# A change to a kernel

A Trainium2 kernel in raw Bass. Each change is traced through the code before it is run; then its result is given, and at the end why.

## The inputs

From the reference program:

~~~python
kernel_name = 'mk_adaln_d1_jaxref_r8_b7d60c'
_drawn_inputs = setup_inputs
def setup_inputs(seed: int=0):
    np.random.seed(seed)
    _w = jnp.asarray
    def _L0_attn_setup():
        import jax, jax.numpy as jnp
        import numpy as np
        B, T, HID = (1, 256, 256)
        H = 16
        D = HID // H
        EPS = 1e-05
        def _layer_norm(x, eps=1e-05):
            mu = jnp.mean(x, axis=-1, keepdims=True)
            var = jnp.mean((x - mu) ** 2, axis=-1, keepdims=True)
            return (x - mu) * jax.lax.rsqrt(var + eps)
        def _feature_map(x, gamma, beta):
            return _layer_norm(x * gamma + beta)
        key = jax.random.key(seed)
        ks = jax.random.split(key, 8)
        s = HID ** (-0.5)
        return {'hidden_states': jax.random.normal(ks[0], (B, T, HID), jnp.float32), 'Wq': jax.random.normal(ks[1], (HID, HID), jnp.float32) * s, 'Wk': jax.random.normal(ks[2], (HID, HID), jnp.float32) * s, 'Wv': jax.random.normal(ks[3], (HID, HID), jnp.float32) * s, 'Wo': jax.random.normal(ks[4], (HID, HID), jnp.float32) * s, 'gamma': 1.0 + 0.1 * jax.random.normal(ks[5], (D,), jnp.float32), 'beta': 0.1 * jax.random.normal(ks[6], (D,), jnp.float32)}
    _L0_attn_in = _L0_attn_setup()
    def _L0_ffn_setup():
        import jax, jax.numpy as jnp
        import numpy as np
        DIM_IN = 256
        DIM_HIDDEN = 1024
        key = jax.random.key(seed)
        k_x, k_g, k_u, k_d = jax.random.split(key, 4)
        s_in = 1.0 / np.sqrt(DIM_IN)
        s_hid = 1.0 / np.sqrt(DIM_HIDDEN)
        x = jax.random.normal(k_x, (4, 256, DIM_IN), dtype=jnp.float32)
        w_gate = jax.random.uniform(k_g, (DIM_HIDDEN, DIM_IN), jnp.float32, -s_in, s_in)
        w_up = jax.random.uniform(k_u, (DIM_HIDDEN, DIM_IN), jnp.float32, -s_in, s_in)
        w_down = jax.random.uniform(k_d, (DIM_IN, DIM_HIDDEN), jnp.float32, -s_hid, s_hid)
        return {'x': x, 'w_gate': w_gate, 'w_up': w_up, 'w_down': w_down}
    _L0_ffn_in = _L0_ffn_setup()
    _L0_c = _w((lambda *s: np.random.randn(*s).astype(np.float32) * 0.05)(4, 256))
    _L0_wmod = _w((lambda *s: np.random.randn(*s).astype(np.float32) * 0.05)(256, 6 * 256) * 256 ** (-0.5))
    _d = {'L0_attn_hidden_states': _L0_attn_in['hidden_states'], 'L0_attn_Wq': _L0_attn_in['Wq'], 'L0_attn_Wk': _L0_attn_in['Wk'], 'L0_attn_Wv': _L0_attn_in['Wv'], 'L0_attn_Wo': _L0_attn_in['Wo'], 'L0_attn_gamma': _L0_attn_in['gamma'], 'L0_attn_beta': _L0_attn_in['beta'], 'L0_ffn_w_gate': _L0_ffn_in['w_gate'], 'L0_ffn_w_up': _L0_ffn_in['w_up'], 'L0_ffn_w_down': _L0_ffn_in['w_down'], 'L0_c': _L0_c, 'L0_wmod': _L0_wmod}
    _x0 = _d['L0_attn_hidden_states']
    _d['L0_attn_hidden_states'] = jax.random.normal(jax.random.fold_in(jax.random.key(seed), 1), (4, 1024, 256), dtype=_x0.dtype)
    del _x0
    return _d
def setup_inputs(seed=0):
    import zlib
    import numpy as np
    out = dict(_drawn_inputs(seed))
    spreads = {}
    factors = {}
    for name, (base, spread) in spreads.items():
        noise = np.random.default_rng([zlib.crc32(name.encode()), seed]).standard_normal(out[name].shape)
        drawn = base * np.exp(spread * noise) if base else spread * noise
        out[name] = jnp.asarray(drawn.astype(out[name].dtype))
    for name, factor in factors.items():
        out[name] = (out[name] * factor).astype(out[name].dtype)
    return out
~~~

## The kernel

This version passes the check below. Parts that the changes do not touch are left out, as marked.

~~~python
import numpy as np
import concourse.bass as bass
from concourse import mybir
from concourse.alu_op_type import AluOpType as ALU
P = 128
BATCH, SEQ, HID = 4, 1024, 256
HEADS, D = 16, 16
FFN = 1024
LN_EPS = 1e-5
ATT_EPS = 1e-5
KT = HID // P
TILES = BATCH * SEQ // P
TPB = SEQ // P
R = D - 1
NF = R * (R + 1) // 2
PARTS = 3
DV = D + 1
PAIRS = HEADS // 2
HALF = HEADS // 2
MT = FFN // P
ST = 4
SUPERS = TILES // ST
# ... lines 23 to 51 left out
def wait(eng, sem, count):
    if isinstance(count, int) and count <= 0:
        return
    eng.wait_ge(sem, count)
def build(nc, x, w_q, w_k, w_v_t, w_o_t, gamma, beta, w_gate_t, w_up_t, w_down_t, c_t, w_mod, const32, const16, out):
# ... lines 57 to 59 left out
    ACT = mybir.ActivationFunctionType
    AX = mybir.AxisListType
    ctx = ExitStack()
    with ctx:
        def sb(name, shape, dt=F32):
            return ctx.enter_context(nc.sbuf_tensor(name, [P] + shape, dt))
        def ps(name, shape, dt=F32):
            return ctx.enter_context(nc.psum_tensor(name, [P] + shape, dt))
        def sem(name):
            return ctx.enter_context(nc.semaphore(name))
# ... lines 70 to 99 left out
        vp = sb("vp", [2, HEADS, PARTS, DV], BF16)
        qT, kT = sb("qT", [PAIRS, P], F16), sb("kT", [PAIRS, P], F16)
        fk, fk_hi, fk_lo = sb("fk", [HEADS, P]), sb("fk_hi", [HEADS, P], F16), sb("fk_lo", [HEADS, P], F16)
        at, at_hi, at_lo = sb("at", [HEADS, P]), sb("at_hi", [HEADS, P], F16), sb("at_lo", [HEADS, P], F16)
        fq, fq_hi, fq_lo = sb("fq", [HEADS, P]), sb("fq_hi", [HEADS, P], F16), sb("fq_lo", [HEADS, P], F16)
        state = sb("state", [HEADS, DV])
        ms_r, ms = sb("ms_r", [HEADS, DV]), sb("ms", [2, PARTS, HEADS, DV], BF16)
        den, rden, o_n = sb("den", [HEADS]), sb("rden", [HEADS]), sb("o_n", [HEADS, D])
        oT_hi, oT_lo = sb("oT_hi", [KT, P], F32R), sb("oT_lo", [KT, P], F32R)
        yg = sb("yg", [HID])
        h2_hi1, h2_lo1 = sb("h2_hi1", [KT, ST * P], F32R), sb("h2_lo1", [KT, ST * P], F32R)
        h2_hi = [wvo_hi[:, :, :, :].rearrange("p i k n -> p i (k n)"), h2_hi1[:, :, :]]
        h2_lo = [wvo_lo[:, :, :, :].rearrange("p i k n -> p i (k n)"), h2_lo1[:, :, :]]
        g_hi, g_lo = wqk_hi, wqk_lo
        w_in = fq[:, :, :].rearrange("p (i k a) n -> p i k (a n)", i=4, k=KT)
        gu, bet_bc = at[:, 0, :], at[:, 1, :]
        silu_cb = at[:, HALF:HEADS, :].rearrange("p (k b) n -> p k b n", k=KT)
        gtmp = [t[:, :, :].rearrange("p h n -> p (h n)") for t in (at, fq)]
        xn2 = raw[:, 0:ST * HID].rearrange("p (i n) -> p i n", i=ST)
        h2 = raw[:, ST * HID:2 * ST * HID].rearrange("p (k n) -> p k n", k=KT)
        sg = fq[:, 0:HALF, :].rearrange("p (k i) n -> p k (i n)", k=2)
        g = fq[:, HALF:HEADS, :].rearrange("p (k i) n -> p k (i n)", k=2)
        yb = fk[:, 0:HALF, :].rearrange("p (i k) n -> p i (k n)", i=ST)
        ob = fk[:, HALF:HEADS, :].rearrange("p (i k) n -> p i (k n)", i=ST)
        big = [ps("big0", [1024]), ps("big1", [1024])]
        acc = ps("acc", [2, 512])
# ... lines 126 to 136 left out
        names = ("xn", "xT", "hT", "h_hi", "h_split", "qk", "v", "sq",
                 "ss", "ra", "rs", "ry0", "rt0", "rt1", "ry", "qn", "q_hi", "k_hi", "q_lo", "k_lo", "v1", "vr1", "v2", "v3",
                 "qTp", "kTp", "qT", "kT", "fk0p", "fk1p", "fk0", "fk1", "fkh0", "fkh1", "fkl0", "fkl1",
                 "sc0p", "sc1p", "at0", "at1", "am0", "am1", "ath0", "ath1", "atl0", "atl1",
                 "fq0p", "fq1p", "fq0", "fq1", "fqh0", "fqh1", "fql0", "fql1", "intra0", "intra1", "accp0", "accp1", "sdp", "state",
# ... lines 142 to 149 left out
        def _(sp):
# ... lines 151 to 157 left out
            for b in range(BATCH):
                sp.dma_start(xs[:, TPB * b:TPB * (b + 1), :],
                             x[SEQ * b:SEQ * (b + 1), :].rearrange("(t p) d -> p t d", p=P)).then_inc(ld_x if b else ld_x0, 16)
                if b == 0:
                    for i, w in enumerate((w_q, w_k, w_v_t, w_o_t)):
                        sp.dma_start(w_in[:, i, :, :], w.rearrange("(k p) n -> p k n", p=P)).then_inc(
                            ld_qk if i < 2 else ld_vo, 16)
                    sp.dma_start(wmod[:, :, 2 * HID:], mod[:, :, 2 * HID:]).then_inc(ld_mod2, 16)
            sp.wait_ge(pr["mods"], 2)
# ... lines 167 to 170 left out
            with sp.Fori(0, SUPERS) as t:
                sp.wait_ge(fb["ob"], t + 1)
                sp.dma_start(out[bass.ds(t * ST * P, ST * P), :].rearrange("(t p) d -> p t d", p=P),
                             ob[:, :, :]).then_inc(fb["stored"], 16)
            sp.wait_ge(fb["stored"], 16 * SUPERS)
        def split_product(out_ap, a_hi, a_lo, b_hi, b_lo, ktiles, first=True, last=True):
            mm = None
            for k in range(ktiles):
                for i, (a, b) in enumerate(((a_hi, b_hi), (a_lo, b_hi), (a_hi, b_lo))):
                    mm = nc.tensor.matmul(out_ap, a(k), b(k), start=first and k == 0 and i == 0,
                                          stop=last and k == ktiles - 1 and i == 2, skip_group_check=True)
            return mm
        @block.tensor
        def _(pe):
            def modulations(params):
                for j, param in params:
                    for k in range(KT):
                        for i in range(KT):
                            o = (j * KT + k) * BATCH
                            mm = nc.tensor.matmul(big[0][:, o:o + BATCH],
                                                  wmod[:, i, param * HID + k * P:param * HID + (k + 1) * P],
                                                  silu_c[:, i, :], start=i == 0, stop=i == KT - 1)
                mm.then_inc(pr["mods"], 1)
# ... lines 194 to 206 left out
            def gate_rows():
# ... lines 208 to 210 left out
                for j, param in enumerate((2, 5)):
                    for b in range(BATCH):
                        dst = (big[1][:, b * HID:(b + 1) * HID] if j == 0 else
                               acc[:, b // 2, (b % 2) * HID:(b % 2 + 1) * HID])
                        for i in range(KT):
                            mm = nc.tensor.matmul(dst, silu_cb[:, i, b, :], wmod[:, i, param * HID:(param + 1) * HID],
                                                  start=i == 0, stop=i == KT - 1)
                    mm.then_inc(pr["gates"], 1)
            def x_transpose(n):
                pe.wait_ge(s["xn"], n + 1)
                for k in range(KT):
                    mm = nc.tensor.transpose(c0[:, k * P:(k + 1) * P], xn[:, k * P:(k + 1) * P], ident)
                mm.then_inc(s["xT"], 1)
            def project_qk(n):
                pe.wait_ge(s["h_hi"], n + 1)
                pe.wait_ge(s["h_split"], n + 1)
                nc.tensor.matmul(c0[:, :], bias_sel[:, :], bias_rows[:, :], start=True, stop=False, skip_group_check=True)
                split_product(c0[:, :], lambda k: h_hi[:, k, :], lambda k: h_lo[:, k, :],
                              lambda k: wqk_hi[:, k, :], lambda k: wqk_lo[:, k, :], KT, first=False).then_inc(s["qk"], 1)
            def project_v(n):
                pe.wait_ge(s["state"], n + 1)
                split_product(c2[:, 0:HID], lambda k: h_hi[:, k, :], lambda k: h_lo[:, k, :],
                              lambda k: wvo_hi[:, 0, k, :], lambda k: wvo_lo[:, 0, k, :], KT).then_inc(s["v"], 1)
            def by_parts(out_ap, hi, lo, parts, start, stop):
                for i, (a, p) in enumerate(((hi, 0), (hi, 1), (hi, 2), (lo, 0), (lo, 1))):
                    mm = nc.tensor.matmul(out_ap, a, parts(p), start=start and i == 0, stop=stop and i == 4,
                                          skip_group_check=True)
                return mm
            def o_transpose(n):
                pe.wait_ge(s["o_n"], n + 1)
                for k in range(KT):
                    mm = nc.tensor.transpose(acc[:, 0, k * P:(k + 1) * P],
                                             o_n[:, :, :].rearrange("p h d -> p (h d)")[:, k * P:(k + 1) * P], ident)
                mm.then_inc(s["oTp"], 1)
            def o_project(n):
                pe.wait_ge(s["oT_hi"], n + 1)
                pe.wait_ge(s["oT_lo"], n + 1)
                split_product(c1[:, 0:HID], lambda k: oT_hi[:, k, :], lambda k: oT_lo[:, k, :],
                              lambda k: wvo_hi[:, 1, k, :], lambda k: wvo_lo[:, 1, k, :], KT).then_inc(s["y"], 1)
            def slot(h):
                return (h % 2) * (HALF // 2) + h // 2
            def inside(n, b, i):
                pe.wait_ge(s["v3"], n + 1)
                pe.wait_ge(s[f"ath{i}"], n + 1)
                pe.wait_ge(s[f"atl{i}"], n + 1)
                for h in range(HALF):
                    a, c = i * HALF + slot(h), i * HALF + h
                    mm = by_parts(acc_h[:, c, :], at_hi[:, a, :], at_lo[:, a, :], lambda p: vp[:, b, c, p, :],
                                  c == 0, False)
                mm.then_inc(s[f"intra{i}"], 1)
            def before(n, b, i):
                pe.wait_ge(s["ms3"], n + 1)
                pe.wait_ge(s[f"fqh{i}"], n + 1)
                pe.wait_ge(s[f"fql{i}"], n + 1)
                for h in range(HALF):
                    a, c = i * HALF + slot(h), i * HALF + h
                    mm = by_parts(acc_h[:, c, :], fq_hi[:, a, :], fq_lo[:, a, :], lambda p: ms[:, b, p, c, :], False, True)
                mm.then_inc(s[f"accp{i}"], 1)
            def state_part(n, b):
                pe.wait_ge(s["v3"], n + 1)
                pe.wait_ge(s["msr"], n + 1)
                for i in range(2):
                    pe.wait_ge(s[f"fkh{i}"], n + 1)
                    pe.wait_ge(s[f"fkl{i}"], n + 1)
                    for h in range(i * HALF, (i + 1) * HALF):
                        mm = by_parts(c2_h[:, h, :], fk_hi[:, h, :], fk_lo[:, h, :], lambda p: vp[:, b, h, p, :], True, True)
                mm.then_inc(s["sdp"], 1)
            def key_features(n, i):
                wait(pe, s[f"fqh{i}"], n)
                for j in range(PAIRS // 2):
                    mm = nc.tensor.matmul(big[i][:, j * 2 * P:(j + 1) * 2 * P], kT[:, i * PAIRS // 2 + j, :], uk,
                                          start=True, stop=True)
                mm.then_inc(s[f"fk{i}p"], 1)
            def scores(n, i):
                pe.wait_ge(s[f"fkh{i}"], n + 1)
                for h in range(HALF):
                    j, e = i * PAIRS // 2 + h // 2, 64 * (h % 2)
                    mm = nc.tensor.matmul(big[i][:, slot(h) * P:(slot(h) + 1) * P], kT[e:e + 64, j, :],
                                          qT[e:e + 64, j, :], start=True, stop=True)
                mm.then_inc(s[f"sc{i}p"], 1)
            def query_features(n, i):
                pe.wait_ge(s[f"at{i}"], n + 1)
                for e in range(2):
                    mm = nc.tensor.matmul(big[i][:, e * 512:(e + 1) * 512], uq[64 * e:64 * e + 64, :],
                                          qT[64 * e:64 * e + 64, i * PAIRS // 2:(i + 1) * PAIRS // 2, :],
                                          start=True, stop=True)
                mm.then_inc(s[f"fq{i}p"], 1)
            def step(n, b, front, back, back2):
                wait(pe, s["yg"], n - 2)
                for c, x16, part, done in ((c0, q16, "q_lo", "qTp"), (c1, k16, "k_lo", "kTp")):
                    pe.wait_ge(s[part], n + 1)
                    for j in range(PAIRS):
                        mm = nc.tensor.transpose(c[:, :].bitcast(F16)[:, j * P:(j + 1) * P],
                                                 x16[:, :, :, :].rearrange("p h r d -> p (h r d)")[:, j * P:(j + 1) * P],
                                                 ident16)
                    mm.then_inc(s[done], 1)
                if isinstance(n, int) and n == 0:
                    pe.wait_ge(pr["g1"], 1)
                    pe.wait_ge(pr["modt"], 4)
                if back2:
                    o_transpose(n - 2)
                project_v(n)
                pe.wait_ge(s["kT"], n + 1)
                key_features(n, 0)
                pe.wait_ge(s["qT"], n + 1)
                if front:
                    x_transpose(n + 1)
                else:
                    h2_transpose(0)
                if back:
                    wait(pe, s["oT_lo"], n - 1)
                    inside(n - 1, 1 - b, 0)
                key_features(n, 1)
                if back2:
                    o_project(n - 2)
                if front:
                    project_qk(n + 1)
                if back:
                    inside(n - 1, 1 - b, 1)
                scores(n, 0)
                pe.wait_ge(s["vr1"], n + 1)
                nc.tensor.matmul(c2[:, 0:HEADS * DV], mix, state[:, :, :].rearrange("p h d -> p (h d)"),
                                 start=True, stop=True).then_inc(s["msp"], 1)
                scores(n, 1)
                if back:
                    before(n - 1, 1 - b, 0)
                query_features(n, 0)
                if back:
                    before(n - 1, 1 - b, 1)
                query_features(n, 1)
                if front:
                    state_part(n, b)
            wg = [w[:, 0, :].rearrange("p (k n) -> p k n", k=KT) for w in (wf_hi, wf_lo)]
            wu = [w[:, 1, :].rearrange("p (k n) -> p k n", k=KT) for w in (wf_hi, wf_lo)]
            wd = [w[:, 2, :].rearrange("p (m n) -> p m n", m=MT) for w in (wf_hi, wf_lo)]
            def h2_transpose(t):
                pe.wait_ge(fb["xn2"], t + 1)
                first = isinstance(t, int) and t == 0
                for k, c in enumerate((c0, c0 if first else c1)):
                    if first and k == 1:
                        pe.wait_ge(fb["h2"], 1)
                    for i in range(ST):
                        mm = nc.tensor.transpose(c[:, i * P:(i + 1) * P], xn2[:, i, k * P:(k + 1) * P], ident)
                    mm.then_inc(fb["hTp"], 1)
            def gate_up(t, m, buf):
                b = big[m % 2]
                if isinstance(t, int) and t == 0:
                    wait(pe, fb["g"], m - 1)
                else:
                    pe.wait_ge(fb["g"], t * MT + m - 1)
                cols = slice(m * P, (m + 1) * P)
                for w, o, done in ((wg, 0, "gate"), (wu, 512, "up")):
                    split_product(b[:, o:o + 512], lambda k: w[0][:, k, cols], lambda k: w[1][:, k, cols],
                                  lambda k: h2_hi[buf][:, k, :], lambda k: h2_lo[buf][:, k, :], KT).then_inc(fb[done], 1)
            def down(t, m):
                pe.wait_ge(fb["ghi"], t * MT + m + 1)
                pe.wait_ge(fb["glo"], t * MT + m + 1)
                if m == 0:
                    wait(pe, fb["yb"], t)
                for i in range(ST):
                    tok = slice(i * P, (i + 1) * P)
                    mm = split_product(acc[:, i // 2, (i % 2) * HID:(i % 2 + 1) * HID],
                                       lambda k: g_hi[:, m % 2, tok], lambda k: g_lo[:, m % 2, tok],
                                       lambda k: wd[0][:, m, :], lambda k: wd[1][:, m, :], 1,
                                       first=m == 0 and i % 2 == 0, last=m == MT - 1)
                if m == MT - 1:
                    mm.then_inc(fb["down"], 1)
                return mm
            def super_tile(t, buf, last):
                pe.wait_ge(fb["h2hi"], t + 1)
                pe.wait_ge(fb["h2lo"], t + 1)
                for m in range(MT):
                    gate_up(t, m, buf)
                    if m > 0:
                        down(t, m - 1)
                    else:
                        down(t - 1, MT - 1)
                    if m == 3 and not last:
                        h2_transpose(t + 1)
            x_transpose(0)
            pe.wait_ge(pr["wqkhi"], 1)
            pe.wait_ge(pr["wqklo"], 1)
            pe.wait_ge(pr["rows"], 3)
            pe.wait_ge(pr["sel"], 1)
            project_qk(0)
            pe.wait_ge(pr["modt"], 2)
            pe.wait_ge(ld_mod2, 16)
# ... lines 398 to 428 left out
            for m in range(3, MT):
                gate_up(0, m, 1)
                down(0, m - 1)
                if m == 3:
                    pe.wait_ge(s["yg"], TILES)
                    h2_transpose(1)
            with pe.Fori(0, SUPERS // 2 - 1) as u:
                super_tile(u * 2 + 1, 0, False)
# ... lines 437 to 440 left out
        def _(act):
            act.wait_ge(ld_small, 80)
            nc.scalar.activation(silu_c[:, :, :], silu_c[:, :, :], ACT.Silu).then_inc(pr["siluc"], 1)
            act.preload_act_table(ACT.Sqrt)
            def roots(time, first, last):
                act.wait_ge(nr["ae"], time)
                nc.scalar.activation(nb[:, first:last], na[:, first:last], ACT.Sqrt).then_inc(nr["s"], 1)
            def modulate(n):
                act.wait_ge(s["xT"], n + 1)
                wait(act, s["h_split"], n)
                for k in range(KT):
                    a = nc.scalar.activation(hT[:, k, :], c0[:, k * P:(k + 1) * P], ACT.Identity,
                                             scale=modt[:, 0, k, bass.ds(n, 1)], bias=modt[:, 1, k, bass.ds(n, 1)])
                a.then_inc(s["hT"], 1)
            def head_squares(n):
                act.wait_ge(s["qk"], n + 1)
                wait(act, s["q_lo"], n)
                wait(act, s["k_lo"], n)
                nc.scalar.activation(sq[:, :, :].rearrange("p h d -> p (h d)"), c0[:, :], ACT.Square).then_inc(s["sq"], 1)
            def head_roots(n):
                act.wait_ge(s["ra"], n + 1)
                wait(act, s["ry0"], n)
                nc.scalar.activation(rs[:, :], ra[:, :], ACT.Sqrt).then_inc(s["rs"], 1)
            def o_hi(n):
                act.wait_ge(s["oTp"], n + 1)
                wait(act, s["y"], n)
                nc.scalar.activation(oT_hi[:, :, :].rearrange("p k n -> p (k n)"), acc[:, 0, 0:HID],
                                     ACT.Copy).then_inc(s["oT_hi"], 1)
            def flat(t, i, w=P):
                return t[:, i * HALF:(i + 1) * HALF, 0:w]
            def key_features(n, i):
                src = big[i][:, :].rearrange("p (h n) -> p h n", h=HALF)[:, :, 0:NF]
                act.wait_ge(s[f"fk{i}p"], n + 1)
                wait(act, s[f"fkl{i}"], n)
                nc.scalar.activation(flat(fk, i, NF), src, ACT.Square).then_inc(s[f"fk{i}"], 1)
                wait(act, s["sdp"], n)
                nc.scalar.activation(flat(fk_hi, i, NF), src, ACT.Square).then_inc(s[f"fkh{i}"], 1)
            def query_features(n, i):
                src = big[i][:, :].rearrange("p (h n) -> p h n", h=HALF)
                act.wait_ge(s[f"fq{i}p"], n + 1)
                wait(act, s[f"fql{i}"], n)
                nc.scalar.activation(flat(fq, i), src, ACT.Square).then_inc(s[f"fq{i}"], 1)
                wait(act, s[f"accp{i}"], n)
                nc.scalar.activation(flat(fq_hi, i), src, ACT.Square).then_inc(s[f"fqh{i}"], 1)
            def weights(n, i):
                act.wait_ge(s[f"sc{i}p"], n + 1)
                if isinstance(n, int) and n == 0:
                    act.wait_ge(pr["gfin"], 1)
                wait(act, s[f"atl{i}"], n)
                nc.scalar.activation(flat(at, i), big[i][:, :].rearrange("p (h n) -> p h n", h=HALF),
                                     ACT.Square).then_inc(s[f"at{i}"], 1)
            def weights_hi(n, i):
                act.wait_ge(s[f"am{i}"], n + 1)
                wait(act, s[f"intra{i}"], n)
                nc.scalar.activation(flat(at_hi, i), flat(at, i), ACT.Copy).then_inc(s[f"ath{i}"], 1)
            def modulate2(t):
                wait(act, fb["h2lo"], t)
                first = isinstance(t, int) and t == 0
                for k, c in enumerate((c0, c0 if first else c1)):
                    act.wait_ge(fb["hTp"], t * 2 + k + 1)
                    nc.scalar.activation(h2[:, k, :], c[:, :], ACT.Identity, scale=modt[:, 2, k, bass.ds(t * ST, 1)],
                                         bias=modt[:, 3, k, bass.ds(t * ST, 1)]).then_inc(fb["h2"], 1)
            def silu(t, m):
                act.wait_ge(fb["gate"], t * MT + m + 1)
                if isinstance(t, int) and t == 0:
                    wait(act, fb["g"], m - 1)
                else:
                    act.wait_ge(fb["g"], t * MT + m - 1)
                nc.scalar.activation(sg[:, m % 2, :], big[m % 2][:, 0:512], ACT.Silu).then_inc(fb["sg"], 1)
            def super_tile(t, last):
                for m in range(MT):
                    silu(t, m)
                    if m == 3 and not last:
                        modulate2(t + 1)
            def step(n, b, front, back, back2):
                act.wait_ge(s["kTp"], n + 1)
                nc.scalar.activation(kT[:, :, :].rearrange("p j n -> p (j n)"), c1[:, :].bitcast(F16),
                                     ACT.Copy).then_inc(s["kT"], 1)
                if back2:
                    o_hi(n - 2)
                act.wait_ge(s["v"], n + 1)
                wait(act, s["intra1"], n - 1)
                wait(act, s["sdp"], n - 1)
                nc.scalar.activation(vp[:, b, :, 0, 0:D], c2[:, 0:HID].rearrange("p (h d) -> p h d", d=D),
                                     ACT.Copy).then_inc(s["v1"], 1)
                if front:
                    modulate(n + 1)
                else:
                    modulate2(0)
                key_features(n, 0)
                key_features(n, 1)
                if front:
                    head_squares(n + 1)
                weights(n, 0)
                if front:
                    head_roots(n + 1)
                weights(n, 1)
                query_features(n, 0)
                query_features(n, 1)
                if not front:
                    o_hi(n - 1)
                weights_hi(n, 0)
                weights_hi(n, 1)
            roots(1, 0, TPB)
            act.wait_ge(pr["wqk"], 1)
            nc.scalar.activation(wqk_hi[:, :, :].rearrange("p k n -> p (k n)"), big[1][:, :], ACT.Copy).then_inc(pr["wqkhi"], 1)
            act.wait_ge(ld_vo, 32)
            nc.scalar.activation(wvo_hi[:, :, :, :], w_in[:, 2:4, :, :], ACT.Copy).then_inc(pr["wvohi"], 1)
            act.wait_ge(pr["modt"], 2)
            modulate(0)
            head_squares(0)
            head_roots(0)
            act.wait_ge(pr["wvolo"], 1)
            for j in range(2):
                if j == 1:
                    roots(2, TPB, TILES)
                act.wait_ge(pr["gates"], j + 1)
                src = big[1][:, :] if j == 0 else acc[:, :, :].rearrange("p a n -> p (a n)")
                nc.scalar.activation(gtmp[1][:, j * BATCH * HID:(j + 1) * BATCH * HID], src, ACT.Abs).then_inc(pr["gabs"], 1)
            for n in range(4):
                step(n, n % 2, True, n > 0, n > 1)
                if n < 3:
                    act.wait_ge(ld_ffn, 16 * (n + 1))
                    nc.scalar.activation(wf_hi[:, n, :], raw, ACT.Copy).then_inc(fb["wfh"], 1)
            with act.Fori(2, TILES // 2 - 1) as u:
                step(u * 2, 0, True, True, True)
                step(u * 2 + 1, 1, True, True, True)
            step(TILES - 2, 0, True, True, True)
            roots(3, 0, TILES - ST)
            step(TILES - 1, 1, False, True, True)
            act.preload_act_table(ACT.Silu)
            act.wait_ge(s["fql0"], TILES)
            silu(0, 0)
            silu(0, 1)
            o_hi(TILES - 1)
            silu(0, 2)
            silu(0, 3)
            modulate2(1)
            silu(0, 4)
            act.preload_act_table(ACT.Sqrt)
            roots(4, TILES - ST, TILES)
            act.preload_act_table(ACT.Silu)
            for m in range(5, MT):
                silu(0, m)
            with act.Fori(0, SUPERS // 2 - 1) as u:
                super_tile(u * 2 + 1, False)
                super_tile(u * 2 + 2, False)
            super_tile(SUPERS - 1, True)
        @block.vector
        def _(dve):
            tt, ts, cp = nc.vector.tensor_tensor, nc.vector.tensor_scalar, nc.vector.tensor_copy
            nc.vector.memset(vp[:, :, :, :, :], 0.0).then_inc(pr["vp0"], 1)
            nc.vector.memset(bias_rows[:, :], 0.0).then_inc(pr["rows0"], 1)
            nc.vector.memset(bias_sel[:, :], 0.0).then_inc(pr["sel0"], 1)
            nc.vector.memset(keep[:, :], 1.0).then_inc(pr["keep0"], 1)
            nc.vector.memset(state[:, :, :], 0.0).then_inc(s["state"], 1)
            dve.wait_ge(pr["keep0"], 1)
            nc.vector.memset(vp[:, :, :, 0, D:DV], 1.0).then_inc(pr["vp"], 1)
            for r in range(3):
                a = nc.vector.memset(bias_sel[32 * r:32 * r + 1, :], 1.0)
            a.then_inc(pr["sel"], 1)
            nc.vector.memset(keep[:, 0:TILES:TPB], 0.0).then_inc(pr["keep"], 1)
            nc.vector.memset(fk_hi[:, :, NF:P], 0.0)
            nc.vector.memset(fk_lo[:, :, NF:P], 0.0).then_inc(pr["fkpad"], 1)
            dve.wait_ge(ld_small, 80)
            ts(gu, helmert, gam[:, 0:1], None, ALU.mult).then_inc(pr["gu"], 1)
            ts(bet_bc, ident, 0.0, bet[:, 0:1], ALU.mult, ALU.add).then_inc(pr["betbc"], 1)
            dve.wait_ge(pr["bias"], 1)
            b_full = acc[:, 0, 0:P]
            cp(bias_p[:, 0, :], b_full).then_inc(pr["bp1"], 1)
            dve.wait_ge(pr["bp1"], 1)
            tt(bias_r[:, :], b_full, bias_p[:, 0, :], ALU.subtract).then_inc(pr["br1"], 1)
            dve.wait_ge(pr["br1"], 1)
            cp(bias_p[:, 1, :], bias_r[:, :]).then_inc(pr["bp2"], 1)
# ... lines 615 to 622 left out
            def stats(first, last):
                for t in range(first, last):
                    nc.vector.bn_stats(bn[:, t, :], xs[:, t, :]).then_inc(pr["bn"], 1)
            def modulation_rows(first, last):
                dve.wait_ge(pr["mods"], last // 2)
                for j in range(first, last):
                    src = big[0][:, j * KT * BATCH:(j + 1) * KT * BATCH].rearrange("p (k b) -> p k b", k=KT)
                    for k in range(KT):
                        a = ts(modt[:, j, k, :].rearrange("p (b t) -> p b t", b=BATCH),
                               src[:, k, :].unsqueeze(2).broadcast_to([P, BATCH, TPB]), 1.0 if j % 2 == 0 else 0.0, None,
                               ALU.add)
                    a.then_inc(pr["modt"], 1)
            def norms(time, first, last):
                m_e, v_e, m_o, v_o = (bn[:, first:last, i] for i in (1, 2, 4, 5))
                a, b, d, mu, r = (x[:, first:last] for x in (na, nb, nd, mean, rstd))
                tt(d, m_e, m_o, ALU.add).then_inc(nr["m"], 1)
                dve.wait_ge(nr["m"], time)
                ts(mu, d, 0.5, None, ALU.mult).then_inc(nr["mean"], 1)
                tt(a, v_e, v_o, ALU.add).then_inc(nr["v"], 1)
                dve.wait_ge(nr["mean"], time)
                tt(d, m_e, m_o, ALU.subtract).then_inc(nr["d"], 1)
                dve.wait_ge(nr["d"], time)
                nc.vector.scalar_tensor_tensor(r, d, 0.25, d, ALU.mult, ALU.mult).then_inc(nr["d2"], 1)
                dve.wait_ge(nr["v"], time)
                dve.wait_ge(nr["d2"], time)
                nc.vector.scalar_tensor_tensor(d, a, 1.0 / HID, r, ALU.mult, ALU.add).then_inc(nr["a"], 1)
                dve.wait_ge(nr["a"], time)
                ts(a, d, LN_EPS, None, ALU.add).then_inc(nr["ae"], 1)
                dve.wait_ge(nr["s"], time)
                nc.vector.reciprocal(d, b).then_inc(nr["y"], 1)
                dve.wait_ge(nr["y"], time)
                nc.vector.scalar_tensor_tensor(b, d, -0.5, d, ALU.mult, ALU.mult).then_inc(nr["t"], 1)
                dve.wait_ge(nr["t"], time)
                tt(r, b, a, ALU.mult).then_inc(nr["u"], 1)
                dve.wait_ge(nr["u"], time)
                nc.vector.scalar_tensor_tensor(r, r, 1.5, d, ALU.add, ALU.mult).then_inc(nr["r"], 1)
                dve.wait_ge(nr["r"], time)
            def row(n):
                return xs[:, bass.ds(n, 1), :].rearrange("p a d -> p (a d)")
            def layer_norm(n):
                wait(dve, s["xT"], n)
                ts(xn[:, :], row(n), mean[:, bass.ds(n, 1)], rstd[:, bass.ds(n, 1)],
                   ALU.subtract, ALU.mult).then_inc(s["xn"], 1)
            def split_h(n):
                dve.wait_ge(s["hT"], n + 1)
                wait(dve, s["v"], n)
                cp(h_hi[:, :, :], hT[:, :, :]).then_inc(s["h_hi"], 1)
                dve.wait_ge(s["h_hi"], n + 1)
                tt(h_lo[:, :, :], hT[:, :, :], h_hi[:, :, :].bitcast(F32), ALU.subtract).then_inc(s["h_split"], 1)
            def head_sums(n):
                dve.wait_ge(s["sq"], n + 1)
                nc.vector.tensor_reduce(rt[:, :], sq[:, :, :], axis=AX.X, op=ALU.add).then_inc(s["ss"], 1)
                dve.wait_ge(s["ss"], n + 1)
                ts(ra[:, :], rt[:, :], 1.0 / D, LN_EPS, ALU.mult, ALU.add).then_inc(s["ra"], 1)
            def head_norms(n, ms_of=None, b=0):
                part = [ms[:, b, i, :, :].rearrange("p h d -> p (h d)") for i in range(PARTS)]
                rest = ms_r[:, :, :].rearrange("p h d -> p (h d)")
                m = ms_of
                if n is not None:
                    dve.wait_ge(s["rs"], n + 1)
                    nc.vector.reciprocal(ry[:, :], rs[:, :]).then_inc(s["ry0"], 1)
                if m is not None:
                    dve.wait_ge(s["msp"], m + 1)
                    wait(dve, s["accp1"], m - 1)
                    ts(part[0], c2[:, 0:HEADS * DV], keep[:, bass.ds(m, 1)], None, ALU.mult).then_inc(s["ms1"], 1)
                if n is not None:
                    dve.wait_ge(s["ry0"], n + 1)
                    nc.vector.scalar_tensor_tensor(rt[:, :], ry[:, :], -0.5, ry[:, :], ALU.mult,
                                                   ALU.mult).then_inc(s["rt0"], 1)
                if m is not None:
                    dve.wait_ge(s["ms1"], m + 1)
                    nc.vector.scalar_tensor_tensor(rest, c2[:, 0:HEADS * DV], keep[:, bass.ds(m, 1)], part[0],
                                                   ALU.mult, ALU.subtract).then_inc(s["msr"], 1)
                if n is not None:
                    dve.wait_ge(s["rt0"], n + 1)
                    tt(rt[:, :], rt[:, :], ra[:, :], ALU.mult).then_inc(s["rt1"], 1)
                if m is not None:
                    dve.wait_ge(s["msr"], m + 1)
                    cp(part[1], rest).then_inc(s["ms2"], 1)
                if n is not None:
                    dve.wait_ge(s["rt1"], n + 1)
                    nc.vector.scalar_tensor_tensor(rt[:, :], rt[:, :], 1.5, ry[:, :], ALU.add, ALU.mult).then_inc(s["ry"], 1)
                if m is not None:
                    dve.wait_ge(s["ms2"], m + 1)
                    tt(part[2], rest, part[1], ALU.subtract).then_inc(s["ms3"], 1)
                if n is not None:
                    dve.wait_ge(s["ry"], n + 1)
                    tt(qn[:, :, :], c0[:, :].rearrange("p (h d) -> p h d", d=D),
                       rt[:, :].unsqueeze(2).broadcast_to([P, 2 * HEADS, D]), ALU.mult).then_inc(s["qn"], 1)
                    dve.wait_ge(s["qn"], n + 1)
                    wait(dve, s["qTp"], n)
                    wait(dve, s["kTp"], n)
                    cp(q16[:, :, 0:2, :], qn[:, 0:HEADS, :].unsqueeze(2).broadcast_to([P, HEADS, 2, D])).then_inc(s["q_hi"], 1)
                    cp(k16[:, :, 0:4:2, :], qn[:, HEADS:, :].unsqueeze(2).broadcast_to([P, HEADS, 2, D])).then_inc(s["k_hi"], 1)
            def split_v(n, b):
                dve.wait_ge(s["v1"], n + 1)
                wait(dve, s["v3"], n)
                tt(v_r1[:, :, :], c2[:, 0:HID].rearrange("p (h d) -> p h d", d=D), vp[:, b, :, 0, 0:D],
                   ALU.subtract).then_inc(s["vr1"], 1)
                dve.wait_ge(s["vr1"], n + 1)
                cp(vp[:, b, :, 1, 0:D], v_r1[:, :, :]).then_inc(s["v2"], 1)
            def update_state(n):
                dve.wait_ge(s["sdp"], n + 1)
                nc.vector.scalar_tensor_tensor(state[:, :, :].rearrange("p h d -> p (h d)"),
                                               state[:, :, :].rearrange("p h d -> p (h d)"), keep[:, bass.ds(n, 1)],
                                               c2[:, 0:HEADS * DV], ALU.mult, ALU.add).then_inc(s["state"], 1)
            def normalize(n):
                dve.wait_ge(s["accp1"], n + 1)
                ts(den[:, :], acc_h[:, :, D], D * ATT_EPS, None, ALU.add).then_inc(s["den"], 1)
                dve.wait_ge(s["den"], n + 1)
                nc.vector.reciprocal(rden[:, :], den[:, :]).then_inc(s["rden"], 1)
                dve.wait_ge(s["rden"], n + 1)
                tt(o_n[:, :, :], acc_h[:, :, 0:D], rden[:, :].unsqueeze(2).broadcast_to([P, HEADS, D]),
                   ALU.mult).then_inc(s["o_n"], 1)
            def o_lo(n):
                dve.wait_ge(s["oT_hi"], n + 1)
                tt(oT_lo[:, :, :].rearrange("p k n -> p (k n)"), acc[:, 0, 0:HID],
                   oT_hi[:, :, :].rearrange("p k n -> p (k n)").bitcast(F32), ALU.subtract).then_inc(s["oT_lo"], 1)
            def gate_y(n):
                dve.wait_ge(s["y"], n + 1)
                wait(dve, s["x1"], n)
                tt(yg[:, :], c1[:, 0:HID], gates[:, 0, bass.ds(n // TPB, 1), :].rearrange("p a d -> p (a d)"),
                   ALU.mult).then_inc(s["yg"], 1)
            def stats2(n):
                dve.wait_ge(s["x1"], n + 1)
                nc.vector.bn_stats(bn[:, bass.ds(n, 1), :].rearrange("p a d -> p (a d)"), row(n)).then_inc(s["bn2"], 1)
            def low(name, n, i, w=P):
                full, hi, lo = {"fk": (fk, fk_hi, fk_lo), "at": (at, at_hi, at_lo), "fq": (fq, fq_hi, fq_lo)}[name]
                hs = slice(i * HALF, (i + 1) * HALF)
                dve.wait_ge(s[f"{name}h{i}"], n + 1)
                tt(lo[:, hs, 0:w], full[:, hs, 0:w], hi[:, hs, 0:w], ALU.subtract).then_inc(s[f"{name}l{i}"], 1)
            def layer_norm2(t):
                wait(dve, fb["hTp"], t * 2)
                for i in range(ST):
                    a = ts(xn2[:, i, :], row(t * ST + i), mean[:, bass.ds(t * ST + i, 1)],
                           rstd[:, bass.ds(t * ST + i, 1)], ALU.subtract, ALU.mult)
                a.then_inc(fb["xn2"], 1)
            def split_h2(t, buf):
                dve.wait_ge(fb["h2"], t * 2 + 2)
                cp(h2_hi[buf], h2[:, :, :]).then_inc(fb["h2hi"], 1)
                dve.wait_ge(fb["h2hi"], t + 1)
                tt(h2_lo[buf], h2[:, :, :], h2_hi[buf].bitcast(F32), ALU.subtract).then_inc(fb["h2lo"], 1)
            def finish(t):
                dve.wait_ge(fb["down"], t + 1)
                wait(dve, fb["ob"], t)
                for i in range(ST):
                    a = tt(yb[:, i, :], acc[:, i // 2, (i % 2) * HID:(i % 2 + 1) * HID],
                           gates[:, 1, bass.ds(t // (TPB // ST), 1), :].rearrange("p a d -> p (a d)"), ALU.mult)
                a.then_inc(fb["yb"], 1)
            def gated(t, m):
                i = m % 2
                dve.wait_ge(fb["sg"], t * MT + m + 1)
                dve.wait_ge(fb["up"], t * MT + m + 1)
                tt(g[:, i, :], big[i][:, 512:1024], sg[:, i, :], ALU.mult).then_inc(fb["g"], 1)
                dve.wait_ge(fb["g"], t * MT + m + 1)
                cp(g_hi[:, i, :], g[:, i, :]).then_inc(fb["ghi"], 1)
                dve.wait_ge(fb["ghi"], t * MT + m + 1)
                tt(g_lo[:, i, :], g[:, i, :], g_hi[:, i, :].bitcast(F32), ALU.subtract).then_inc(fb["glo"], 1)
            def super_tile(t, buf, last):
                for m in range(MT):
                    gated(t, m)
                    if m == 0:
                        finish(t - 1)
                    if m == 1 and not last:
                        layer_norm2(t + 1)
                    if m == 4 and not last:
                        split_h2(t + 1, 1 - buf)
            def step(n, b, front, back, back2):
                dve.wait_ge(s["qTp"], n + 1)
                cp(qT[:, :, :].rearrange("p j n -> p (j n)"), c0[:, :].bitcast(F16)).then_inc(s["qT"], 1)
                if back:
                    low("at", n - 1, 1)
                if back2:
                    o_lo(n - 2)
                split_v(n, b)
                if front:
                    split_h(n + 1)
                else:
                    split_h2(0, 1)
                low("fk", n, 0, NF)
                if front:
                    head_sums(n + 1)
                if back2:
                    gate_y(n - 2)
                low("fk", n, 1, NF)
                head_norms(n + 1 if front else None, n, b)
                if back:
                    normalize(n - 1)
                if front:
                    update_state(n)
                low("fq", n, 0)
                if not front:
                    o_lo(n - 1)
                low("at", n, 0)
                if front and not (isinstance(n, int) and n == TILES - 2):
                    layer_norm(n + 2)
                if back2:
                    stats2(n - 2)
            dve.wait_ge(pr["vp"], 1)
            dve.wait_ge(pr["fkpad"], 1)
            dve.wait_ge(pr["keep"], 1)
            dve.wait_ge(ld_x0, 16)
            stats(0, TPB)
            modulation_rows(0, 2)
            dve.wait_ge(pr["bn"], TPB)
            norms(1, 0, TPB)
            layer_norm(0)
            dve.wait_ge(pr["wqkhi"], 1)
            tt(wqk_lo[:, :, :].rearrange("p k n -> p (k n)"), big[1][:, :],
               wqk_hi[:, :, :].rearrange("p k n -> p (k n)").bitcast(F32), ALU.subtract).then_inc(pr["wqklo"], 1)
            split_h(0)
            dve.wait_ge(pr["wvohi"], 1)
            tt(wvo_lo[:, :, :, :], w_in[:, 2:4, :, :], wvo_hi[:, :, :, :].bitcast(F32), ALU.subtract).then_inc(pr["wvolo"], 1)
            head_sums(0)
            head_norms(0)
            layer_norm(1)
            dve.wait_ge(ld_x, 16 * (BATCH - 1))
            stats(TPB, TILES)
            dve.wait_ge(pr["bn"], TILES)
            norms(2, TPB, TILES)
            modulation_rows(2, 4)
            for j in range(2):
                dve.wait_ge(pr["gabs"], j + 1)
                src = big[1][:, :] if j == 0 else acc[:, :, :].rearrange("p a n -> p (a n)")
                cols = slice(j * BATCH * HID, (j + 1) * BATCH * HID)
                a = ts(gtmp[0][:, cols], src, 0.0, 2.0, ALU.is_ge, ALU.mult)
            a.then_inc(pr["g1"], 1)
            b = ts(gtmp[1], gtmp[1], 0.25, None, ALU.max)
            b.then_inc(pr["g2"], 1)
            dve.wait_ge(pr["g1"], 1)
            dve.wait_ge(pr["g2"], 1)
            nc.vector.scalar_tensor_tensor(gates[:, :, :, :].rearrange("p j b n -> p (j b n)"), gtmp[0], -1.0,
                                           gtmp[1], ALU.add, ALU.mult).then_inc(pr["gfin"], 1)
            dve.wait_ge(pr["gfin"], 1)
            for n in range(4):
                step(n, n % 2, True, n > 0, n > 1)
            with dve.Fori(2, TILES // 2 - 1) as u:
                step(u * 2, 0, True, True, True)
                step(u * 2 + 1, 1, True, True, True)
            step(TILES - 2, 0, True, True, True)
            norms(3, 0, TILES - ST)
            layer_norm2(0)
            step(TILES - 1, 1, False, True, True)
            low("at", TILES - 1, 1)
            dve.wait_ge(s["fql1"], TILES)
            gate_y(TILES - 2)
            gated(0, 0)
            stats2(TILES - 2)
            gated(0, 1)
            normalize(TILES - 1)
            o_lo(TILES - 1)
            layer_norm2(1)
            gate_y(TILES - 1)
            dve.wait_ge(fb["down0"], 1)
            gated(0, 2)
            stats2(TILES - 1)
            gated(0, 3)
            gated(0, 4)
            split_h2(1, 0)
            norms(4, TILES - ST, TILES)
            for m in range(5, MT):
                gated(0, m)
            with dve.Fori(0, SUPERS // 2 - 1) as u:
                super_tile(u * 2 + 1, 0, False)
                super_tile(u * 2 + 2, 1, False)
            super_tile(SUPERS - 1, 0, True)
            finish(SUPERS - 1)
        @block.gpsimd
        def _(pool):
            nc.gpsimd.memset(tick[:, :], 0.0).then_inc(pr["tick"], 1)
            pool.wait_ge(pr["tick"], 1)
            def low_parts(n):
                pool.wait_ge(s["q_hi"], n + 1)
                nc.gpsimd.tensor_tensor(q16[:, :, 2:4, :], qn[:, 0:HEADS, :].unsqueeze(2).broadcast_to([P, HEADS, 2, D]),
                                        q16[:, :, 0:2, :], ALU.subtract).then_inc(s["q_lo"], 1)
                pool.wait_ge(s["k_hi"], n + 1)
                nc.gpsimd.tensor_tensor(k16[:, :, 1:4:2, :], qn[:, HEADS:, :].unsqueeze(2).broadcast_to([P, HEADS, 2, D]),
                                        k16[:, :, 0:4:2, :], ALU.subtract).then_inc(s["k_lo"], 1)
            def mask(n):
                for i in range(2):
                    a = at[:, i * HALF:(i + 1) * HALF, :]
                    pool.wait_ge(s[f"at{i}"], n + 1)
                    nc.gpsimd.tensor_tensor(tick[:, 2 + i:3 + i], tick[:, 0:1], tick[:, 1:2], ALU.add).then_inc(pr["tick"], 1)
                    nc.gpsimd.affine_select(out=a, in_=a, pattern=[[0, HALF], [1, P]], compare_op=ALU.is_ge, fill=0.0,
                                            base=0, channel_multiplier=-1).then_inc(s[f"am{i}"], 1)
            def residual(n):
                pool.wait_ge(s["yg"], n + 1)
                x1 = xs[:, bass.ds(n, 1), :].rearrange("p a d -> p (a d)")
                nc.gpsimd.tensor_tensor(x1, x1, yg[:, :], ALU.add).then_inc(s["x1"], 1)
            def third_v(n, b):
                pool.wait_ge(s["v2"], n + 1)
                nc.gpsimd.tensor_tensor(vp[:, b, :, 2, 0:D], v_r1[:, :, :], vp[:, b, :, 1, 0:D], ALU.subtract).then_inc(s["v3"], 1)
            def low_fq1(n):
                pool.wait_ge(s["fqh1"], n + 1)
                hs = slice(HALF, HEADS)
                nc.gpsimd.tensor_tensor(fq_lo[:, hs, :], fq[:, hs, :], fq_hi[:, hs, :], ALU.subtract).then_inc(s["fql1"], 1)
            def step(n, b, front, back, back2):
                third_v(n, b)
                mask(n)
                if back2:
                    residual(n - 2)
                if front:
                    low_parts(n + 1)
                low_fq1(n)
# ... lines 927 to 940 left out
            def finish(t):
                pool.wait_ge(fb["yb"], t + 1)
                wait(pool, fb["stored"], t * 16)
                nc.gpsimd.tensor_tensor(ob[:, :, :], xs[:, bass.ds(t * ST, ST), :], yb[:, :, :], ALU.add).then_inc(fb["ob"], 1)
            finish(0)
            with pool.Fori(1, SUPERS) as t:
                finish(t)
def kernel(L0_attn_hidden_states, L0_attn_Wq, L0_attn_Wk, L0_attn_Wv, L0_attn_Wo, L0_attn_gamma, L0_attn_beta,
# ... lines 949 to 953 left out
    arrays = {
# ... lines 955 to 959 left out
        "in_gamma": _np.tile(_np.asarray(L0_attn_gamma), P // D).reshape(P, 1),
        "in_beta": _np.tile(_np.asarray(L0_attn_beta), P // D).reshape(P, 1),
# ... lines 962 to 971 left out
    args = [nc.dram_tensor(k, a.shape, mybir.dt.from_np(a.dtype), kind="ExternalInput").ap() for k, a in arrays.items()]
    out = nc.dram_tensor("out", (BATCH * SEQ, HID), mybir.dt.float32, kind="ExternalOutput").ap()
# ... lines 974 to 977 left out
~~~

## The check

Each version is built for the chip and then run in the instruction-level simulator with its race detector on. The run must end, and the outputs must be finite and agree with the reference within bounds. A version can fail by a data race, a semaphore race, a deadlock, NaN or inf, wrong values, a read of memory that it has not written, or a refusal by the build. The simulator fills memory that was never written with NaN and refuses most reads of bytes that still belong to an earlier tile.

## Change 1, to the kernel above

~~~diff
--- before.py
+++ after.py
@@ -304,34 +304,35 @@
                                                  x16[:, :, :, :].rearrange("p h r d -> p (h r d)")[:, j * P:(j + 1) * P],
                                                  ident16)
                     mm.then_inc(s[done], 1)
+                if front:
+                    pe.wait_ge(s["qT"], n + 1)
+                    x_transpose(n + 1)
                 if isinstance(n, int) and n == 0:
                     pe.wait_ge(pr["g1"], 1)
                     pe.wait_ge(pr["modt"], 4)
                 if back2:
                     o_transpose(n - 2)
-                project_v(n)
                 pe.wait_ge(s["kT"], n + 1)
                 key_features(n, 0)
-                pe.wait_ge(s["qT"], n + 1)
+                project_v(n)
+                key_features(n, 1)
                 if front:
-                    x_transpose(n + 1)
-                else:
-                    h2_transpose(0)
+                    project_qk(n + 1)
                 if back:
                     wait(pe, s["oT_lo"], n - 1)
                     inside(n - 1, 1 - b, 0)
-                key_features(n, 1)
                 if back2:
                     o_project(n - 2)
-                if front:
-                    project_qk(n + 1)
                 if back:
                     inside(n - 1, 1 - b, 1)
+                pe.wait_ge(s["qT"], n + 1)
                 scores(n, 0)
                 pe.wait_ge(s["vr1"], n + 1)
                 nc.tensor.matmul(c2[:, 0:HEADS * DV], mix, state[:, :, :].rearrange("p h d -> p (h d)"),
                                  start=True, stop=True).then_inc(s["msp"], 1)
                 scores(n, 1)
+                if not front:
+                    h2_transpose(0)
                 if back:
                     before(n - 1, 1 - b, 0)
                 query_features(n, 0)
@@ -516,18 +517,16 @@
                 act.wait_ge(s["kTp"], n + 1)
                 nc.scalar.activation(kT[:, :, :].rearrange("p j n -> p (j n)"), c1[:, :].bitcast(F16),
                                      ACT.Copy).then_inc(s["kT"], 1)
+                if front:
+                    modulate(n + 1)
                 if back2:
                     o_hi(n - 2)
+                key_features(n, 0)
                 act.wait_ge(s["v"], n + 1)
                 wait(act, s["intra1"], n - 1)
                 wait(act, s["sdp"], n - 1)
                 nc.scalar.activation(vp[:, b, :, 0, 0:D], c2[:, 0:HID].rearrange("p (h d) -> p h d", d=D),
                                      ACT.Copy).then_inc(s["v1"], 1)
-                if front:
-                    modulate(n + 1)
-                else:
-                    modulate2(0)
-                key_features(n, 0)
                 key_features(n, 1)
                 if front:
                     head_squares(n + 1)
@@ -535,6 +534,9 @@
                 if front:
                     head_roots(n + 1)
                 weights(n, 1)
+                if not front:
+                    roots(3, 0, TILES - ST)
+                    modulate2(0)
                 query_features(n, 0)
                 query_features(n, 1)
                 if not front:
@@ -566,7 +568,6 @@
                 step(u * 2, 0, True, True, True)
                 step(u * 2 + 1, 1, True, True, True)
             step(TILES - 2, 0, True, True, True)
-            roots(3, 0, TILES - ST)
             step(TILES - 1, 1, False, True, True)
             act.preload_act_table(ACT.Silu)
             act.wait_ge(s["fql0"], TILES)
@@ -791,29 +792,31 @@
                 dve.wait_ge(s["qTp"], n + 1)
                 cp(qT[:, :, :].rearrange("p j n -> p (j n)"), c0[:, :].bitcast(F16)).then_inc(s["qT"], 1)
                 if back:
+                    low("at", n - 1, 0)
                     low("at", n - 1, 1)
                 if back2:
                     o_lo(n - 2)
-                split_v(n, b)
                 if front:
                     split_h(n + 1)
-                else:
-                    split_h2(0, 1)
                 low("fk", n, 0, NF)
+                split_v(n, b)
                 if front:
                     head_sums(n + 1)
                 if back2:
                     gate_y(n - 2)
                 low("fk", n, 1, NF)
                 head_norms(n + 1 if front else None, n, b)
+                if not front:
+                    norms(3, 0, TILES - ST)
+                    layer_norm2(0)
+                    split_h2(0, 1)
                 if back:
                     normalize(n - 1)
+                low("fq", n, 0)
                 if front:
                     update_state(n)
-                low("fq", n, 0)
                 if not front:
                     o_lo(n - 1)
-                low("at", n, 0)
                 if front and not (isinstance(n, int) and n == TILES - 2):
                     layer_norm(n + 2)
                 if back2:
@@ -860,9 +863,8 @@
                 step(u * 2, 0, True, True, True)
                 step(u * 2 + 1, 1, True, True, True)
             step(TILES - 2, 0, True, True, True)
-            norms(3, 0, TILES - ST)
-            layer_norm2(0)
             step(TILES - 1, 1, False, True, True)
+            low("at", TILES - 1, 0)
             low("at", TILES - 1, 1)
             dve.wait_ge(s["fql1"], TILES)
             gate_y(TILES - 2)
~~~

### Trace

**Step 1. Hunks in order.**
- PE step: `x_transpose(n + 1)` with the `qT` wait moves ahead of the `g1`/`modt` wait (c0). `project_v(n)` moves behind `key_features(n, 0)` (c2, big[0]). `key_features(n, 1)` and `project_qk(n + 1)` move ahead of `inside(n - 1, 1 - b, 0)` (big[1], c0, acc). The `qT` wait reappears before `scores`. `h2_transpose(0)` moves behind `scores(n, 1)` (c0, xn2).
- ACT step: `modulate(n + 1)` moves ahead of `o_hi`, and `key_features(n, 0)` ahead of the v1 copy. In the last step `roots(3, ...)` and `modulate2(0)` run after `weights(n, 1)`. The outer `roots(3)` goes.
- DVE step: `low("at", ., 0)` is delayed by one step (`atl0`). `split_h` and `low("fk", n, 0)` go ahead of `split_v`. `norms(3)`, `layer_norm2(0)` and `split_h2(0, 1)` follow `head_norms` in the last step. `low("fq", n, 0)` goes ahead of `update_state`.
- DVE tail: `norms(3)` and `layer_norm2(0)` are removed, and `low("at", TILES - 1, 0)` is added.

**Step 2. c0 in a middle step, n = 5.** Can the early `x_transpose(6)` overwrite query transposes still being read? The reader is DVE `cp(qT..., c0...)`, and `pe.wait_ge(s["qT"], 6)` stands directly before the call. Older c0 readers, `head_squares(5)` and `qn`, precede `q_lo` = 6, which the transposes await. `x_transpose(6)` needs `xn` = 7, given by `layer_norm(6)` at the end of DVE step 4. ACT `modulate(6)` reads c0 after `xT` = 7. `project_qk(6)` rewrites c0 after `h_split` = 7, and `split_h(6)` waits `hT` = 7. The c0 chain is ordered.

**Step 3. c1, c2 and acc.** c1: `o_project(3)` still follows `pe.wait_ge(s["kT"], n + 1)`, so the kT copy has ended; `gate_y(2)` is covered by `wait(pe, s["yg"], n - 2)`. c2: `project_v(5)` waits `state` = 6, the memset plus `update_state(0..4)`, so the last c2 reader is done. The mix matmul waits `vr1` = 6, which follows v1; `state_part` waits `msr`. The definition of c2 is left out, but its users keep these waits even if it lies in an acc bank. acc: `o_transpose(3)` waits `o_n` = 4; `inside(4, ., 0)` waits `oT_lo` = 4 before overwriting what `o_hi(3)` and `o_lo(3)` read. No unordered pair appears.

**Step 4. big[0] and big[1].** `key_features(5, 0)` waits `fqh0` = 5, the second and last ACT read of the previous scores-to-query use. `key_features(5, 1)` waits `fqh1` = 5. `scores(5, i)` waits `fkh{i}` = 6, incremented by the second Square of two. `query_features(5, i)` waits `at{i}` = 6. Each bank changes hands under a semaphore attached to its last reader, which is the completion signal that the Trainium skill's PSUM page asks for.

**Step 5. The delayed `low("at", ., 0)`.** Can `weights(5, 0)` overwrite `at` half 0 while DVE still subtracts tile 4? ACT has `wait(act, s["atl0"], 5)`, and the new call in DVE step 5 makes the fifth increment (tile 4). Can `at_lo` be overwritten under `inside(3, ., 0)`? The low waits `ath0` = 5, and `weights_hi(4, 0)` waited `intra0` = 4. First trips: step 0 makes none and needs none; step 1 makes the first, as `inside(0, ., 0)` requires. Steps 1 to 31 give 31, and the added tail line gives 32. The counts match.

**Step 6. h_hi, vp and the other lows.** `split_h(6)` now precedes `split_v(5)`; does it overwrite h_hi under `project_v(5)`? `wait(dve, s["v"], n)` is called with n = 6, so v(5) has finished. vp slot b is protected in ACT by `intra1` ≥ 4 and `sdp` ≥ 4, unchanged. `low("fk", 5, 0)` waits `fkh0` = 6, which waited `sdp` = 5. `low("fq", 5, 0)` waits `fqh0` = 6, which waited `accp0` = 5. These close on the quoted waits.

**Step 7. Does a middle step deadlock?** DVE copies qT; PE transposes x; ACT copies kT and modulates on `xT`. PE does `o_transpose(3)`, `key_features(5, 0)`, `project_v(5)`. ACT does `o_hi(3)`, both Squares, then v1 on `v` = 6. DVE does two at lows on last step's `ath`, then `o_lo(3)` on `oT_hi` = 4, and `split_h(6)` on `hT` and `v`, both already reachable. PE then has `project_qk(6)`, `inside`, `o_project(3)`. ACT `head_squares(6)` feeds `head_sums(6)`; `gate_y(3)` has y. PE `scores(5, 0)` releases `weights`, then `head_roots(6)`, then `head_norms(6, 5)`. `low("fq", 5, 0)` before `update_state(5)` needs only `query_features(5, 0)`, which does not depend on `update_state(5)`. `state_part` needs `msr`, `v3`, `fkl` and the two query passes. No cycle.

**Step 8. The start, n = 0.** `x_transpose(1)` now precedes the `g1` wait. It writes only c0; the gate products use big[1] and acc, and the modulation rows use big[0]. DVE qT(0) follows `gfin`, so it cannot come before the gates; `gate_rows` is partly left out, and its call lies before or outside `step`. `key_features(0, 0)` and `project_v(0)` remain behind `g1` and `modt` 4. `xn` = 2 comes from the prologue.

**Step 9. The last step, n = 31.** PE issues `scores(31, 1)` and then waits `xn2` = 1. ACT finishes `weights(31, 1)` and enters `roots(3)`, waiting `ae` = 3. DVE leaves `head_norms(None, 31)` after `ms3` (msp was issued before), runs `norms(3)`, gets `nr["s"]` = 3, then `layer_norm2(0)`. PE transposes into c0; ACT gives `h2` = 1; PE, waiting on that, reuses c0; ACT gives `h2` = 2; `split_h2(0, 1)` completes. PE then runs `before(30, ., .)`, freeing `normalize(30)`. The circle question closes, since each party's next need is already issued.

Are statistics ready? `norms(3)` takes tiles 0..27, and `stats2(27)` ran in DVE step 29, earlier than before relative to its reader. The last first-layer use of mean and rstd is `layer_norm(31)` in step 29, so overwriting them is late enough. `nr` times run 1, 2, 3, 4 once each on both engines.

**Step 10. The tail.** ACT `o_hi(30)` waits `oTp` = 31; the issuing PE line is left out, but `normalize(30)`, its input, precedes `low("fq", 31, 0)` and `o_lo(30)`. `weights_hi(31, 0)` follows, and the added low then supplies `atl0` = 32 ahead of `gate_y(30)`. No DVE line before it waits on `inside(31, ., .)`.

**Step 11. Forecast.** No fault was found. The riskiest new access is `at` half 0, held over into the next step, closed by `wait(act, s[f"atl{i}"], n)`; next is the last-step handshake of step 9. The residual doubt is the left-out PE tail. The version is expected to pass.

Verdict before the run: it passes the check (chance of passing: 87 in 100).

### Result

The version passed the check.

## Why change 1 passed

A near version deadlocked:

~~~text
DeadlockException: Deadlock detected!
simulate(): machine quiescent with 36 timeline(s) still parked — deadlock:
  core 0 I-2571: parked on SemWait { wait: SyncWait { sync_type: semaphore, id: 230, ant_name: Some("f_xn2"), wait_mode: sem_ge_imm, wait_value: Some(1), wait_reg: None }, receive_overhead_ns: 29 }
  core 0 I-4296: parked on SemWait { wait: SyncWait { sync_type: semaphore, id: 147, ant_name: Some("nr_ae"), wait_mode: sem_ge_imm, wait_value: Some(3), wait_reg: None }, receive_overhead_ns: 8 }
[cut]
~~~

From that version to this one:

~~~diff
--- before.py
+++ after.py
@@ -793,4 +793,5 @@
                 cp(qT[:, :, :].rearrange("p j n -> p (j n)"), c0[:, :].bitcast(F16)).then_inc(s["qT"], 1)
                 if back:
+                    low("at", n - 1, 0)
                     low("at", n - 1, 1)
                 if back2:
@@ -806,16 +807,15 @@
                 low("fk", n, 1, NF)
                 head_norms(n + 1 if front else None, n, b)
-                if back:
-                    normalize(n - 1)
-                if front:
-                    update_state(n)
-                else:
+                if not front:
                     norms(3, 0, TILES - ST)
                     layer_norm2(0)
                     split_h2(0, 1)
+                if back:
+                    normalize(n - 1)
                 low("fq", n, 0)
+                if front:
+                    update_state(n)
                 if not front:
                     o_lo(n - 1)
-                low("at", n, 0)
                 if front and not (isinstance(n, int) and n == TILES - 2):
                     layer_norm(n + 2)
@@ -865,4 +865,5 @@
             step(TILES - 2, 0, True, True, True)
             step(TILES - 1, 1, False, True, True)
+            low("at", TILES - 1, 0)
             low("at", TILES - 1, 1)
             dve.wait_ge(s["fql1"], TILES)
~~~

The tightest place is the last step, n = 31. There PE issues `h2_transpose(0)`, which waits for `fb["xn2"]` = 1, ahead of `before(30, ...)`. ACT runs `roots(3, 0, TILES - ST)` after `weights(n, 1)`, waiting for `nr["ae"]` = 3. Both increments come from DVE, through `norms(3, ...)` and `layer_norm2(0)`. In this version those calls stand before `normalize(n - 1)`, so DVE reaches them without needing `before(30, ...)`.

The near version called `normalize(n - 1)` first. It waits for `s["accp1"]` = 31, which `before(30, ..., 1)` increments, and PE issues that only behind `h2_transpose(0)`. So PE waits for `xn2`, and the DVE code that would supply it sits behind `accp1`. The message matches: I-2571 is parked on `f_xn2` at 1 and I-4296 on `nr_ae` at 3. The DVE instruction falls in the cut part, so that it is the `accp1` wait is likely, from the code.

The rule, from the code: each engine works through its listed waits in order, so a producer must not stand behind a wait that its own consumer can satisfy only behind its own wait for that producer. The delayed `low("at", n - 1, 0)` is held by `wait(act, s[f"atl{i}"], n)`.

The trace in hindsight. Step 9 decided it. It followed `scores(31, 1)`, the `xn2` wait, `ae` = 3, then `norms(3)`, `layer_norm2(0)`, `split_h2(0, 1)`, and only afterwards `before(30, ...)` and `normalize(30)`; the near version's message points to that same handshake.

Step 8 rested partly on `gate_rows`, which is partly left out. The definitions of c0, c1 and c2 are left out, so steps 2, 3 and 8 inferred from their users. Step 10 rested on a left-out PE line for the `oTp` producer. The pass settles the doubt about the left-out PE tail for the simulator run; on a chip this is not run.

To carry over. When one engine's wait is moved ahead of work that a second engine needs, check that the second engine issues the awaited producer before its own wait on that work, above all in a peeled last step where extra calls are inserted.
